# A change to a kernel

A Trainium2 kernel in raw Bass. Each change is traced through the code before it is run; then its result is given, and at the end why.

## The inputs

From the reference program:

~~~python
kernel_name = 'mk_prb_d1_jaxref_r4_d640e3'
~~~

The reference program's inputs, by name, type and shape:

~~~text
L0_attn_hidden_states: float32 [16, 512, 256]
L0_attn_up_w: float32 [512, 256]
L0_attn_gate_w: float32 [512, 256]
L0_attn_conv_w: float32 [512, 4]
L0_attn_conv_b: float32 [512]
L0_attn_q_w: float32 [64, 512]
L0_attn_k_w: float32 [64, 512]
L0_attn_g_w: float32 [64, 512]
L0_attn_g_b: float32 [64]
L0_attn_tau_w: float32 [64, 512]
L0_attn_tau_b: float32 [64]
L0_attn_ig_w1: float32 [16, 512]
L0_attn_ig_w2: float32 [512, 16]
L0_attn_ig_b2: float32 [512]
L0_attn_residual_weight: float32 [512]
L0_attn_norm_weight: float32 [512]
L0_attn_down_w: float32 [256, 512]
L0_ffn_w1_w: float32 [1024, 256]
L0_ffn_w1_s: float32 [1024]
L0_ffn_w2_w: float32 [1024, 256]
L0_ffn_w2_s: float32 [1024]
L0_ffn_h1_w: float32 [1024, 1024]
L0_ffn_h1_s: float32 [1024]
L0_ffn_h2_w: float32 [1024, 1024]
L0_ffn_h2_s: float32 [1024]
L0_ffn_w3_w: float32 [256, 1024]
L0_ffn_w3_s: float32 [256]
~~~

## The kernel

This version passes the check below. Parts that the changes do not touch are left out, as marked.

~~~python
# ... lines 1 to 3 stand in the diff
from concourse import mybir
F32 = mybir.dt.float32
F32R = mybir.dt.float32r
ALU = mybir.AluOpType
ACT = mybir.ActivationFunctionType
P = 128
B, T, H = 16, 512, 256
DI, K, R, W = 512, 64, 16, 4
F = 1024
CH = 128
NC = 2
N = CH * NC
HALVES = T // N
HB, DB, FB = H // P, DI // P, F // P
LEVELS = 7
UP = CH // 2
MOVING = 3 * CH // 2
STEP = (32, 8, 2)
# ... lines 22 to 37 stand in the diff
    e = (np.cos(np.pi * (np.arange(400) + 0.5) / 400) + 1) / 2
    c = np.polynomial.Chebyshev.fit(e, np.log1p(e) / e, LOG_DEG, domain=[0, 1])
    return [float(x) for x in c.convert(kind=np.polynomial.Polynomial).coef]
class Signal:
    def __init__(self, sem, per_half, primed=0):
        self.sem, self.n, self.primed = sem, per_half, primed
    def at(self, half, k=None):
        seq, place = half
        k = self.n if k is None else k
        return seq * (HALVES * self.n) + (place * self.n + k + self.primed)
class SeqSignal:
    def __init__(self, sem, per_seq):
        self.sem, self.n = sem, per_seq
    def at(self, seq, k=None):
        return seq * self.n + (self.n if k is None else k)
def layer_program(nc, x, stage_w, ig1t, ig2t, convw, convb, projb, resw, normw, s1, s2, sh1, sh2, s3, ident,
                  masks, out):
    ctx = ExitStack()
    with ctx:
        def sb(name, shape, dt=F32):
            return ctx.enter_context(nc.sbuf_tensor(name, shape, dt))
        def sig(name, per_half, primed=0):
# ... lines 60 to 62 left out
        def sem(name):
            return ctx.enter_context(nc.semaphore(name))
        def at_same_place(name, shape, dt, place):
            return nc.alloc_sbuf_tensor_at(name, shape, dt, offset=place)
# ... lines 67 to 72 left out
        wwhole_place = next_place()
        wwhole = sb("wwhole", [P, len(WHOLE), STAGE], F32R)
        whi = sb("whi", [P, len(SPLIT), STAGE], F32R)
        wlo = sb("wlo", [P, len(SPLIT), STAGE], F32R)
        combs = sb("combs", [P, HB, 2, R], F32R)
        ig1w = sb("ig1w", [P, DB, R])
        ig2s = sb("ig2s", [ZK, DI], F32R)
        convw_s = sb("convw_s", [P, DB, W])
        convb_s = sb("convb_s", [P, DB])
        projb_s = sb("projb_s", [P, 1])
        projb_half = sb("projb_half", [P, 1])
        resw_s = sb("resw_s", [P, DB])
        normw_s = sb("normw_s", [P, DB])
        s1_s, s2_s = sb("s1_s", [P, FB]), sb("s2_s", [P, FB])
        sh1_s, sh2_s = sb("sh1_s", [P, FB]), sb("sh2_s", [P, FB])
        s3_s = sb("s3_s", [P, H])
        ident_s = sb("ident_s", [P, P])
        pair_mask = sb("pair_mask", [P, UP])
        in_block = [sb(f"in_block{m}", [P, CH // m]) for m in (2, 8, 32)]
        sub_block = [sb(f"sub_block{m}", [P, 4]) for m in (2, 8)]
# ... lines 93 to 98 stand in the diff
        xin = sb("xin", [P, HALVES, NC, H])
        lie_off(7)
        xnth, xntl = sb("xnth", [P, HB, N], F32R), sb("xntl", [P, HB, N], F32R)
# ... lines 102 to 110 stand in the diff
        raw = sb("raw", [P, 2, 2, N])
        xbuf = sb("xbuf", [P, DB, W - 1 + N])
        shift = sb("shift", [P, DB, N])
        lie_off(7)
        parth, partl = sb("parth", [P, DB, N], F32R), sb("partl", [P, DB, N], F32R)
        sgate = sb("sgate", [P, DB, N])
        zs = sb("zs", [ZK, N], F32R)
        v = sb("v", [P, NC, DI])
        small = sb("small", [P, UP + 8 * CH])
        work = sb("work", [P, DB * N + NC * H + N])
        tanhv = work[:, 0:NC * DI].rearrange("p (c d) -> p c d", c=NC)
        lev_k = [work[:, i * CH:(i + 1) * CH] for i in range(3)]
        lev_q = [work[:, 3 * CH + 2 * MOVING + UP:4 * CH + 2 * MOVING + UP],
                 work[:, 3 * CH:3 * CH + MOVING], work[:, 3 * CH + MOVING:3 * CH + 2 * MOVING]]
        lev_1 = work[:, 3 * CH + 2 * MOVING:3 * CH + 2 * MOVING + UP]
        near = work[:, CH:3 * CH + 2 * MOVING + UP]
# ... lines 127 to 132 stand in the diff
        kdq = sb("kdq", [P, N], F32R)
        kd, qhl = kdq[:].rearrange("p (c a k) -> p c a k", c=NC, a=2), kdq[:]
        state_low, state = mixed[0:K, 0:DI], mixed[0:K, DI:2 * DI]
        stats = sb("stats", [P, NC, 6])
# ... lines 137 to 142 stand in the diff
        fb = [ctx.enter_context(nc.psum_tensor(f"fb{i}", [P, 512], F32)) for i in range(4)]
        abx = ctx.enter_context(nc.psum_tensor("ab", [P, 4, 512], F32))
# ... lines 145 to 155 stand in the diff
        up_mm, z_mm, l1_mm, gate_mm = sig("up_mm", 2), sig("z_mm", 1), sig("l1_mm", FB), sig("gate_mm", 2)
        xt_mm, ig_mm, pr_mm, dg_mm = sig("xt_mm", NC), sig("ig_mm", NC), sig("pr_mm", 1), sig("dg_mm", 1)
# ... lines 158 to 160 left out
        rs_mm, ln_mm, w3_mm = sig("rs_mm", 1), sig("ln_mm", 1, 1), sig("w3_mm", 1, 1)
# ... lines 162 to 184 left out
        msq_d, fin_d, stat_d, var_d, xn_d, ln_lo = (sig("msq_d", 1, 1), sig("fin_d", 5, 5), sig("stat_d", 3, 3),
# ... lines 186 to 189 left out
        q_s, k_s, bsum, t1, t2, t3, t4, t5 = (small[:, UP + i * CH:UP + (i + 1) * CH] for i in range(8))
        pair_q, kg = small[:, 0:UP + CH], t4
# ... lines 192 to 204 stand in the diff
        def later(ap, m, r):
            return ap.rearrange("p (s t) -> p s t", t=4 * m)[:, :, (r + 1) * m:]
        def streamed(ap, m, r):
            first, n = (0, 3, 5)[r] * CH // 4, (3 - r) * CH // 4
            return ap[..., first:first + n].rearrange("p (s t) -> p s t" if len(ap.shape) == 2 else "p c (s t) -> p c s t", t=(3 - r) * m)
        def rounds(engine):
            return nc.Fori(0, B - 1, engines=[engine.engine], hint_back_edge=True)
        block = ctx.enter_context(nc.Block())
# ... lines 213 to 230 stand in the diff
                if i < 2:
                    sp.wait_ge(w3_mm.sem, w3_mm.at((seq, p - 1)))
                else:
                    used, m_used = LOADS[i - 2]
                    mm = {"w1": l1_mm, "h1": h1_mm, "h2": h2_mm}[used]
                    sp.wait_ge(mm.sem, mm.at(me, m_used + 1))
                if name == "w3":
                    src, dst = stage_w[CHUNKS.index(f"w3{m}")], stream[:, i % 2, :]
                else:
                    first, n = CHUNKS.index(name + "0"), 4 if name == "w1" else FB
                    src = stage_w[first:first + n, :, m * P:(m + 1) * P].rearrange("k p o -> p k o")
                    dst = stream[:, i % 2, 0:n * P].rearrange("p (k o) -> p k o", k=n)
                sp.dma_start(dst, src).then_inc(stream_in[i % 2], 16)
            def half(seq, p, last, exact):
                me = (seq, p)
                if not (last and p == HALVES - 1):
                    if p == 0:
                        sp.wait_ge(x_out[1], seq * 16 + 16)
                        sp.dma_start(xin[:, 1, :, :], x[seq * HALVES + 1]).then_inc(x_in[1], 16)
                    else:
# ... lines 251 to 258 stand in the diff
                with rounds(sp) as seq:
                    for p in range(HALVES):
                        half(seq, p, False, exact)
                for p in range(HALVES):
                    half(B - 1, p, True, exact)
            sp.wait_ge(flag_dve, 2)
            inexact_weights = sp.value_load(general[0:1, 0:1])
# ... lines 266 to 271 stand in the diff
        @block.gpsimd
        def _(pool):
            pool.memset(minus_half[:], -0.5).then_inc(prep_pool, 1)
            pool.memset(ones[:], 1.0).then_inc(prep_pool, 1)
            pool.memset(xbuf[:], 0.0).then_inc(prep_pool, 1)
            pool.memset(later_k[:], 1.0).then_inc(prep_pool, 1)
            pool.wait_ge(prep_pool, 1)
            def normalise(me):
                pool.wait_ge(var_d.sem, var_d.at(me))
                pool.tensor_tensor(rstd[:], varp[:], minus_half[:], ALU.pow).then_inc(rstd_d.sem, 1)
            def half(seq, p, last):
                me = (seq, p)
                pool.wait_ge(qk_ev.sem, qk_ev.at(me, 2 * NC))
                pool.tensor_tensor(k_sq[:], k_s, k_s, ALU.mult).then_inc(ksq_d.sem, 1)
                pool.wait_ge(ss_d.sem, ss_d.at(me))
                pool.tensor_tensor(rkn[:], ssk[:], minus_half[:], ALU.pow).then_inc(rkn_d.sem, 1)
                if not (last and p == HALVES - 1):
                    normalise(me)
                pool.wait_ge(msq_d.sem, msq_d.at(me))
                pool.tensor_tensor(rms[:], msq[:], minus_half[:], ALU.pow).then_inc(rms_d.sem, 1)
# ... lines 292 to 298 left out
        def _(pe):
# ... lines 300 to 308 left out
            def ffn_weight(exact, name, k, m):
# ... lines 310 to 316 left out
                return stream[:, LOADS.index((name, m)) % 2, k * P:(k + 1) * P]
            def loaded(exact, me, name, m):
                if not exact:
# ... lines 320 to 342 stand in the diff
                    pe.wait_ge(kd_lo.sem, kd_lo.at(me[0]))
                for h in range(HB):
# ... lines 345 to 357 stand in the diff
                    pe.matmul(ab[2][0:R, 0:N], combs[:, k, 0, :], xl[:, k, :], start=False, stop=False)
                pe.matmul(ab[2][0:Z, 0:N], both[1], xh[:, 1, :], start=False, stop=True).then_inc(z_mm.sem, 1)
                for b in range(2):
                    pe.wait_ge(o_d.sem, o_d.at(prev, b + 1))
                    for m in (2 * b, 2 * b + 1):
                        pairs = []
                        for k in range(HB):
                            pairs += three(*split_w("up", k, m * P, (m + 1) * P, DI), xh[:, k, :], xl[:, k, :])
                        mm = wide(ab[b][:, (m % 2) * N:(m % 2 + 1) * N], pairs)
                    mm.then_inc(up_mm.sem, 1)
                def layer1(m):
# ... lines 369 to 372 left out
                    elif m >= 4:
                        pe.wait_ge(l1_d.sem, l1_d.at(me, m - 3))
                    loaded(exact, me, "w1", m)
# ... lines 376 to 381 stand in the diff
                    mm.then_inc(l1_mm.sem, 1)
                def gate(b):
                    if b == 0:
                        pe.wait_ge(z_lo.sem, z_lo.at(me))
                    else:
                        pe.wait_ge(fin_d.sem, fin_d.at(prev))
                    for m in (2 * b, 2 * b + 1):
                        pairs = []
                        for k in range(HB):
# ... lines 391 to 405 stand in the diff
                        input_gate(0)
                    layer1(m)
                for c in range(NC):
                    pe.wait_ge(x_ev.sem, x_ev.at(me))
                    for d in range(DB):
                        mm = pe.transpose(ab[c][:, d * P:(d + 1) * P], xbuf[:, d, W - 1 + c * CH:W - 1 + (c + 1) * CH], ident_s[:])
                    mm.then_inc(xt_mm.sem, 1)
                input_gate(1)
# ... lines 414 to 419 stand in the diff
                        lo = j * DI + k * P
# ... lines 421 to 426 stand in the diff
                    for k in range(FB):
# ... lines 428 to 430 left out
                        for m in range(outs):
                            wb = ffn_weight(exact, name, k, m)
                            mm = wide(fb[m // 2][:, (m % 2) * N:(m % 2 + 1) * N], [(wb, a) for a in parts(exact, ih[:, k, :], il[:, k, :])],
# ... lines 434 to 537 left out
                for c in range(NC):
# ... lines 539 to 543 left out
                    mm = wide(ab[3][:, c * H:(c + 1) * H], pairs)
                mm.then_inc(dn_mm.sem, 1)
                pe.wait_ge(sqsum_d.sem, sqsum_d.at(me))
                pe.wait_ge(gelu2_d.sem, gelu2_d.at(me, 4))
                for c in range(NC):
                    mm = pe.matmul(fb[1][:, c:c + 1], sqsum[:, c * CH:(c + 1) * CH], ones[:, 0:1], start=True, stop=True)
                mm.then_inc(rs_mm.sem, 1)
# ... lines 551 to 559 stand in the diff
            pe.wait_ge(flag_dve, 2)
            inexact_weights = pe.value_load(general[0:1, 0:1])
# ... lines 562 to 566 left out
        def _(act):
            def ln_high(me):
                act.wait_ge(ln_mm.sem, ln_mm.at(me))
# ... lines 570 to 596 stand in the diff
                        act.wait_ge(halo_d.sem, halo_d.at(prev))
                    act.activation(xbuf[:, 2 * b:2 * b + 2, W - 1:], ab[b][:].rearrange("p (d t) -> p d t", d=2), ACT.Copy).then_inc(x_ev.sem, 1)
                    act.wait_ge(x_ev.sem, x_ev.at(me, b + 1))
                    for d in (2 * b, 2 * b + 1):
                        act.activation(shift[:, d, :], xbuf[:, d, 0:N], ACT.Identity, bias=convb_s[:, d:d + 1],
                                       scale=convw_s[:, d, 0:1]).then_inc(tap0.sem, 1)
                act.wait_ge(z_mm.sem, z_mm.at(me))
                for part in (0, 2):
                    act.activation(zs[Z * part:Z * (part + 1), :], ab[2][0:Z, 0:N], ACT.Copy).then_inc(z_ev.sem, 1)
                def high(src, dst, b, done):
                    act.activation(dst[:, 2 * b:2 * b + 2, :], src, ACT.Copy).then_inc(done.sem, 1)
# ... lines 608 to 613 stand in the diff
                    if m >= 4:
                        act.wait_ge(l1_d.sem, l1_d.at(me, m - 3))
                    act.activation(silu1[:, m % 4, :], fb[m % 4][:, 0:N], ACT.Silu, scale=s1_s[:, m:m + 1]).then_inc(silu_d.sem, 1)
# ... lines 617 to 619 left out
                def gate(b):
                    act.wait_ge(gate_mm.sem, gate_mm.at(me, b + 1))
                    act.activation(sgate[:, 2 * b:2 * b + 2, :], ab[2 + b][:].rearrange("p (d t) -> p d t", d=2), ACT.Silu).then_inc(gate_ev.sem, 1)
# ... lines 623 to 646 stand in the diff
                                   scale=0.5).then_inc(qk_ev.sem, 1)
                act.preload_act_table_set("natural_log_exp_and_others")
# ... lines 649 to 651 left out
                for c in range(NC):
                    act.activation(k_s[rows(c), :], ab[2][K:P, c * CH:(c + 1) * CH], ACT.Copy).then_inc(qk_ev.sem, 1)
# ... lines 654 to 698 left out
                for b in range(4):
# ... lines 700 to 704 left out
                    if b == 0:
                        act.wait_ge(att_d.sem, att_d.at(me))
                        act.activation(att[:, 1, :], att[:, 1, :], ACT.Copy, scale=rkn[:, 1:2]).then_inc(att_sc.sem, 1)
                        act.activation(atth[:, 0, :], att[:, 0, :], ACT.Copy, scale=rkn[:, 0:1]).then_inc(att_hi.sem, 1)
                    if b == 2 and p == 0:
                        act.wait_ge(su_mm.sem, su_mm.at(seq))
                        act.activation(state_low, ab[3][rows(1), :], ACT.Copy).then_inc(st_copy.sem, 1)
                if not (last and p == HALVES - 1):
                    ln_high(me)
                act.activation(sq[:], sgate[:], ACT.Square).then_inc(sq_d.sem, 1)
                if p == 0:
# ... lines 716 to 727 stand in the diff
            for s in (o_d, fin_d, msq_d, halo_d, w3_mm):
                dve.sem_inc(s.sem, s.primed)
            def low(dst, src, hi):
                return dve.tensor_tensor(dst, src, hi.bitcast(F32), ALU.subtract)
            def statistics(me):
                seq, p = me
                if p == -1:
                    nxt = 0
                    dve.wait_ge(x_in[0], 16)
                else:
                    nxt = 1 - p
                    dve.wait_ge(x_in[nxt], seq * 16 + (16 if p == 0 else 32))
                for c in range(NC):
                    dve.bn_stats(stats[:, c, :], xin[:, nxt, c, :]).then_inc(stat_d.sem, 1)
            def variances(me):
                for c in range(NC):
                    ag = dve.bn_aggr(mv[:, c, :], stats[:, c, :])
                ag.then_inc(stat_d.sem, 1)
                dve.wait_ge(stat_d.sem, stat_d.at(me, 3))
                dve.tensor_scalar(varp[:], mv[:, :, 1], EPS, None, ALU.add).then_inc(var_d.sem, 1)
            def normalise(me):
                seq, p = me
                nxt = 0 if p == -1 else 1 - p
                dve.wait_ge(rstd_d.sem, rstd_d.at(me))
                for c in range(NC):
                    ts = dve.tensor_scalar(xn[:, c, :], xin[:, nxt, c, :], mv[:, c, 0:1], rstd[:, c:c + 1], ALU.subtract, ALU.mult)
                ts.then_inc(xn_d.sem, 1)
# ... lines 755 to 812 stand in the diff
                    dve.wait_ge(silu_d.sem, silu_d.at(me, m + 1))
                    dve.scalar_tensor_tensor(raw[:, (m // 2) % 2, m % 2, :], fb[m % 4][:, N:2 * N], s2_s[:, m:m + 1],
                                             silu1[:, m % 4, :], ALU.mult, ALU.mult).then_inc(l1_d.sem, 1)
                def hid0(b):
                    dve.wait_ge(hid0_hi.sem, hid0_hi.at(me, b + 1))
                    low(hid0l[:, 2 * b:2 * b + 2, :], raw[:, b % 2, :, :], hid0h[:, 2 * b:2 * b + 2, :]).then_inc(hid0_lo.sem, 1)
                def conv(j):
                    for d in range(DB):
                        if j == 1:
                            dve.wait_ge(tap0.sem, tap0.at(me, d + 1))
                        else:
                            dve.wait_ge(conv_d.sem, conv_d.at(me, (j - 2) * DB + d + 1))
                        dve.scalar_tensor_tensor(shift[:, d, :], xbuf[:, d, j:j + N], convw_s[:, d, j:j + 1], shift[:, d, :],
                                                 ALU.mult, ALU.add).then_inc(conv_d.sem, 1)
                conv(1)
# ... lines 828 to 848 stand in the diff
                    ins.then_inc(gs.sem, 1)
# ... lines 850 to 1043 left out
                if p == 0:
                    dve.wait_ge(st_hi.sem, st_hi.at(seq))
                    low(statel[rows(0), :], state, stateh[rows(0), :])
                    low(statel[rows(1), :], state, stateh[rows(0), :]).then_inc(st_lo.sem, 1)
                dve.wait_ge(rs_mm.sem, rs_mm.at(me))
                dve.tensor_scalar(msq[:], fb[1][:, 0:NC], 1.0 / DI, EPS, ALU.mult, ALU.add).then_inc(msq_d.sem, 1)
                dve.wait_ge(fin_d.sem, fin_d.at(me, 3))
                dve.wait_ge(rms_d.sem, rms_d.at(me))
# ... lines 1052 to 1062 stand in the diff
    from concourse import mybir as _mybir
    from concourse.bass_utils import run_bass_kernel_spmd as _run
    a = {n.removeprefix("L0_"): _np.asarray(v) for n, v in inputs.items()}
    def blocks(w):
# ... lines 1067 to 1070 left out
    up, w3 = a["attn_up_w"], blocks(a["ffn_w3_w"])
# ... lines 1072 to 1080 left out
    masks = _np.zeros((P, LEVELS, UP), _np.float32)
# ... lines 1082 to 1103 left out
    for name, v in arrays.items():
        arrays[name] = v = _np.ascontiguousarray(v)
        args.append(nc.dram_tensor(name, v.shape, _mybir.dt.from_np(v.dtype), kind="ExternalInput").ap())
# ... lines 1107 to 1111 left out
~~~

## The check

Each version is built for the chip and then run in the instruction-level simulator with its race detector on. The run must end, and the outputs must be finite and agree with the reference within bounds. A version can fail by a data race, a semaphore race, a deadlock, NaN or inf, wrong values, a read of memory that it has not written, or a refusal by the build. The simulator fills memory that was never written with NaN and refuses most reads of bytes that still belong to an earlier tile.

## Change 1, to the kernel above

~~~diff
--- before.py
+++ after.py
@@ -1,3 +1,4 @@
+import itertools
 from contextlib import ExitStack
 import concourse.bass as bass
 import numpy as np
@@ -22,16 +23,20 @@
 EPS = 1e-5
 KEPS2 = 1e-24
 STAGE = 1024
-SLOTS = 8
 LOG_DEG = 10
-CHUNKS = (["up"] + [f"w1{k}" for k in range(2)] + [f"w2{k}" for k in range(2)] + ["gate", "proj"]
-          + [f"h1{k}" for k in range(5)] + ["comb"] + [f"h1{k}" for k in range(5, 8)] + ["down"]
-          + [f"h2{k}" for k in range(8)] + ["w30", "w31"])
+CHUNKS = (["up", "comb", "gate"] + [f"{w}{k}" for w in ("w1", "w2") for k in range(2)] + ["proj"]
+          + [f"h1{k}" for k in range(8)] + ["down"] + [f"h2{k}" for k in range(8)] + ["w30", "w31"])
+ROUNDED = ("up", "comb", "gate", "proj", "down")
 Z = 2 * R
 ZB = 3 * Z
 ZK = ZB + 2
-COMB = CHUNKS.index("comb")
 SPLIT = {"up": 0, "gate": 1, "proj": 2, "down": 3}
+ACT_FLAGS = {"first": ("w10", "w11", "w20", "w21"), 0: ("h10",), 1: ("h11",), 2: ("h12",), 3: ("h13",), 4: ("h14",), 5: ("h15",), 6: ("h16",)}
+ACT_LAST = ("h17", "down", "h20", "h22", "h23", "h25", "h26", "w30")
+DVE_ROUNDS = {1: ("h10",), 2: ("h11",), 3: ("h12",), 4: ("h13",), 5: ("h14",), 6: ("h15",), 7: ("h16",)}
+DVE_FLAGS = ("h21", "h24", "h27", "w31")
+DVE_LAST = ("tables", "w10", "w11", "w20", "w21", "h17", "down", "h21", "h20", "h22", "h24", "h23", "h27", "h25", "h26", "w31", "w30")
+ACT_FLAGGED = [name for names in (*ACT_FLAGS.values(), ACT_LAST) for name in names if name != "down"]
 LOADS = [(n, m) for n in ("w1", "h1", "h2") for m in range(FB)] + [("w3", 0), ("w3", 1)]
 WHOLE = {n: i for i, n in enumerate(c for c in CHUNKS if c not in SPLIT and c != "comb")}
 def log1p_ratio():
@@ -93,6 +98,7 @@
         ones = sb("ones", [P, CH])
         minus_half = sb("minus_half", [P, NC])
         stream = at_same_place("stream", [P, 2, STAGE], F32, wwhole_place)
+        wplain = at_same_place("wplain", [P, len(WHOLE), STAGE], F32, wwhole_place)
         inexact = sb("inexact", [P, len(WHOLE)])
         inexact_sum = sb("inexact_sum", [P, 1])
         general = sb("general", [1, 1], mybir.dt.int32)
@@ -102,9 +108,9 @@
         hid0h, hid0l = sb("hid0h", [P, FB, N], F32R), sb("hid0l", [P, FB, N], F32R)
         hid1_place = next_place()
         hid1h, hid1l = sb("hid1h", [P, FB, N], F32R), sb("hid1l", [P, FB, N], F32R)
-        stage_more = at_same_place("stage_more", [P, 2, STAGE], F32, hid1_place)
-        ig2raw = at_same_place("ig2raw", [ZK, DI], F32, hid1_place + 4 * FB * N)
+        stage = at_same_place("stage", [P, 4, STAGE], F32, hid1_place)
         mixed = sb("mixed", [P, 4 * N])
+        ig2raw = mixed[0:ZK, 0:DI]
         silu1 = mixed[:].rearrange("p (a t) -> p a t", a=4)
         mprod = mixed[:, 0:NC * UP].rearrange("p (c u) -> p c u", c=NC)
         ffn = mixed[:, 0:NC * H].rearrange("p (c h) -> p c h", c=NC)
@@ -127,6 +133,7 @@
         sq = work[:, 0:DB * N].rearrange("p (d t) -> p d t", d=DB)
         xn = work[:, DB * N:DB * N + NC * H].rearrange("p (c h) -> p c h", c=NC)
         sqsum = work[:, DB * N + NC * H:]
+        xplain = work[:, DB * N:DB * N + HB * N].rearrange("p (h t) -> p h t", h=HB)
         att = sb("att", [P, NC, CH])
         atth, attl = sb("atth", [P, 2, CH], F32R), sb("attl", [P, 2, CH], F32R)
         stateh, statel = sb("stateh", [P, DI], F32R), sb("statel", [P, DI], F32R)
@@ -137,6 +144,7 @@
         mv = sb("mv", [P, NC, 2])
         varp, rstd = sb("varp", [P, NC]), sb("rstd", [P, NC])
         ssk, rkn = sb("ssk", [P, NC]), sb("rkn", [P, NC])
+        flag_out = stage[:, 0:2, :]
         msq, rms = sb("msq", [P, NC]), sb("rms", [P, NC])
         later_k, earlier_q = sb("later_k", [P, 1]), sb("earlier_q", [P, 1])
         k_sq, nb = sb("k_sq", [P, CH]), sb("nb", [P, 4])
@@ -145,11 +153,12 @@
         ab = [abx[:, i, :] for i in range(4)]
         lev_out = [abx[:, 0:2, 0:CH], abx[:, 2:4, CH:CH + MOVING], abx[:, 0:2, CH:CH + MOVING]]
         pair_out = abx[:, 0:2, CH + MOVING:]
-        const_in = sem("const_in")
-        stage_in = [sem(f"stage_in{i}") for i in range(SLOTS)]
-        prep_act, prep_dve, prep_pe, prep_pool = sem("prep_act"), sem("prep_dve"), sem("prep_pe"), sem("prep_pool")
-        flag_pe, flag_dve, ig2_d = sem("flag_pe"), sem("flag_dve"), sem("ig2_d")
-        block_d = sem("block_d")
+        const_in, late_in = sem("const_in"), sem("late_in")
+        stage_in = {name: sem(f"stage_in_{name}") for name in CHUNKS}
+        rounded_hi, rounded_lo, comb_mm, prep_pool = sem("rounded_hi"), sem("rounded_lo"), sem("comb_mm"), sem("prep_pool")
+        flag_pe, flag_dve, flag_act, ig2_d, xplain_d = sem("flag_pe"), sem("flag_dve"), sem("flag_act"), sem("ig2_d"), sem("xplain_d")
+        block_d, flag_each, zs_one, rounded_whole, projb_d = (sem("block_d"), sem("flag_each"), sem("zs_one"), sem("rounded_whole"),
+                                                              sem("projb_d"))
         stream_in = [sem(f"stream_in{i}") for i in range(2)]
         x_in = [sem(f"x_in{i}") for i in range(HALVES)]
         x_out = [sem(f"x_out{i}") for i in range(HALVES)]
@@ -192,13 +201,19 @@
         nbt = nb[:, 3:4]
         e2, odd = att[:, 0, :], att[:, 1, :]
         vh, vl = (t[:].rearrange("p d t -> p (d t)").rearrange("p (c d) -> p c d", c=NC) for t in (parth, partl))
-        CONSTS = [(ig1w, ig1t), (ig2raw[ZB:ZB + 1, :], ig2t[R:R + 1, :]), (ig2raw[ZB + 1:ZK, :], ig2t[R:R + 1, :]), (convw_s, convw), (convb_s, convb), (projb_s, projb), (resw_s, resw),
-                  (normw_s, normw), (s1_s, s1), (s2_s, s2), (sh1_s, sh1), (sh2_s, sh2), (s3_s, s3), (ident_s, ident),
-                  (pair_mask, masks[:, LEVELS - 1, :])] + [(ig2raw[i * R:(i + 1) * R, :], ig2t[0:R, :]) for i in range(6)]
-        def stage_slot(n):
-            return (sgate[:].rearrange("p d t -> p (d t)"), shift[:].rearrange("p d t -> p (d t)"),
-                    v[:].rearrange("p c d -> p (c d)"), raw[:].rearrange("p a b t -> p (a b t)"), stage_more[:, 0, :], stage_more[:, 1, :],
-                    mixed[:], small[:, 0:STAGE])[n % SLOTS]
+        EARLY = ([(ident_s, ident), (ig1w, ig1t), (convw_s, convw), (convb_s, convb), (ig2raw[ZB:ZB + 1, :], ig2t[R:R + 1, :]),
+                  (ig2raw[ZB + 1:ZK, :], ig2t[R:R + 1, :])] + [(ig2raw[i * R:(i + 1) * R, :], ig2t[0:R, :]) for i in range(6)]
+                 + [(s1_s, s1), (s2_s, s2)])
+        LATE = [(projb_s, projb), (normw_s, normw), (resw_s, resw), (sh1_s, sh1), (sh2_s, sh2), (s3_s, s3),
+                (pair_mask, masks[:, LEVELS - 1, :])]
+        def stage_of(name):
+            if name == "comb":
+                return small[:, 0:STAGE]
+            return stage[:, ("up", "gate", "proj", "down").index(name), :] if name in SPLIT else wplain[:, WHOLE[name], :]
+        def low_bits(name):
+            return stage_of(name).bitcast(mybir.dt.uint16).rearrange("p (o two) -> p o two", two=2)[:, :, 0]
+        def is_rounded(name):
+            return ROUNDED.index(name) + 1
         def rows(c):
             return slice(c * K, (c + 1) * K)
         kx, qs = t3[rows(1), :], small[rows(0), UP + 4 * CH:UP + 6 * CH].rearrange("p (c t) -> p c t", c=NC)
@@ -213,18 +228,17 @@
         @block.sync
         def _(sp):
             sp.sem_inc(x_out[1], 16)
-            loaded = 0
-            for n in range(len(CHUNKS)):
-                if n >= SLOTS:
-                    sp.wait_ge(prep_act, n - SLOTS + 1)
-                    sp.wait_ge(prep_dve, n - SLOTS + 1)
-                sp.dma_start(stage_slot(n), stage_w[n]).then_inc(stage_in[n % SLOTS], 16)
-                if n == 0:
+            early, late = iter(EARLY), iter(LATE)
+            def constants(some, count, landed):
+                for dst, src in itertools.islice(some, count):
+                    sp.dma_start(dst[:], src).then_inc(landed, 16)
+            for n, name in enumerate(CHUNKS):
+                sp.dma_start(stage_of(name), stage_w[n]).then_inc(stage_in[name], 16)
+                if name == "up":
                     sp.dma_start(xin[:, 0, :, :], x[0]).then_inc(x_in[0], 16)
-                for dst, src in CONSTS[loaded:loaded + (1 if n < 4 else 2)] if n else []:
-                    sp.dma_start(dst[:], src).then_inc(const_in, 16)
-                    loaded += 1
-            assert loaded == len(CONSTS)
+                constants(early, 2, const_in)
+                if n >= len(EARLY) // 2:
+                    constants(late, 1, late_in)
             def load_weights(me, i):
                 seq, p = me
                 name, m = LOADS[i]
@@ -251,8 +265,11 @@
                         sp.wait_ge(x_out[0], seq * 16 + 16)
                         sp.dma_start(xin[:, 0, :, :], x[seq * HALVES + HALVES]).then_inc(x_in[0], 16)
                 if not exact:
-                    for i in range(len(LOADS)):
+                    for i in range(FB, len(LOADS)):
                         load_weights(me, i)
+                    if not (last and p == HALVES - 1):
+                        for i in range(FB):
+                            load_weights((seq, p + 1), i)
                 sp.wait_ge(fin_d.sem, fin_d.at(me))
                 sp.dma_start(out[seq * HALVES + p], xin[:, p, :, :]).then_inc(x_out[p], 16)
             def sequences(exact):
@@ -266,6 +283,7 @@
             with sp.If(inexact_weights == 0):
                 sequences(True)
             with sp.Else():
+                sp.wait_ge(l1_mm.sem, l1_mm.at((0, 0)))
                 sequences(False)
             sp.wait_ge(x_out[0], B * 16)
             sp.wait_ge(x_out[1], B * 16 + 16)
@@ -320,23 +338,9 @@
                     seq, p = me
                     i = LOADS.index((name, m))
                     per_half = len(LOADS) // 2
-                    pe.wait_ge(stream_in[i % 2], seq * (16 * HALVES * per_half) + 16 * (p * per_half + i // 2 + 1))
+                    pe.wait_ge(stream_in[i % 2], seq * (16 * HALVES * per_half) + 16 * (p * per_half + i // 2 + 1 - FB // 2))
             def parts(exact, *aps):
                 return aps if exact else tuple(a.bitcast(F32) for a in aps)
-            up, w10 = whi[:, SPLIT["up"], :], wwhole[:, WHOLE["w10"], :]
-            def plain(bank, count):
-                for i in range(count):
-                    w, t = i // 2 % 6 * P, i % 2 * N
-                    pe.matmul(fb[bank][:, 0:N], up[:, w:w + P], w10[:, t:t + N], start=(i == 0), stop=(i == count - 1))
-            pe.wait_ge(prep_act, CHUNKS.index("w10") + 1)
-            plain(3, 34)
-            pe.wait_ge(const_in, 16 * len(CONSTS))
-            pe.wait_ge(stage_in[COMB % SLOTS], 16 * (COMB // SLOTS + 1))
-            for h in range(HB):
-                for d in range(DB):
-                    mm = pe.matmul(ab[0][:, h * R:(h + 1) * R], stage_slot(COMB)[:, d * H + h * P:d * H + (h + 1) * P],
-                                   ig1w[:, d, :], start=(d == 0), stop=(d == DB - 1))
-            mm.then_inc(prep_pe, 1)
             def ln_transpose(me, first=False):
                 pe.wait_ge(xn_d.sem, xn_d.at(me))
                 if not first and me[1] == 0:
@@ -345,13 +349,22 @@
                     for c in range(NC):
                         mm = pe.transpose(ab[2][:, h * N + c * CH:h * N + (c + 1) * CH], xn[:, c, h * P:(h + 1) * P], ident_s[:])
                 mm.then_inc(ln_mm.sem, 1)
+            pe.wait_ge(const_in, 16 * len(EARLY))
+            pe.wait_ge(stage_in["comb"], 16)
+            for h in range(HB):
+                for d in range(DB):
+                    mm = pe.matmul(ab[0][:, h * R:(h + 1) * R], stage_of("comb")[:, d * H + h * P:d * H + (h + 1) * P],
+                                   ig1w[:, d, :], start=(d == 0), stop=(d == DB - 1))
+            mm.then_inc(comb_mm, 1)
             ln_transpose((0, -1), True)
-            plain(2, 96)
-            def half(seq, p, last, exact):
+            def before(seq, p, exact, first=False):
                 me, prev = (seq, p), (seq, p - 1)
                 xh, xl = xnth, xntl
                 pe.wait_ge(ln_hi.sem, ln_hi.at(prev))
                 pe.wait_ge(ln_lo.sem, ln_lo.at(prev))
+                if first:
+                    pe.wait_ge(rounded_hi, is_rounded("comb"))
+                    pe.wait_ge(rounded_lo, is_rounded("comb"))
                 both = [combs[:, k, :, :].rearrange("p a r -> p (a r)") for k in range(HB)]
                 pe.matmul(ab[2][0:Z, 0:N], both[0], xh[:, 0, :], start=True, stop=False)
                 for k in range(HB):
@@ -376,6 +389,9 @@
                     for j, w in enumerate(("w1", "w2")):
                         pairs = []
                         for k in range(HB):
+                            if first:
+                                pairs.append((wplain[:, WHOLE[f"{w}{k}"], m * P:(m + 1) * P], xplain[:, k, :]))
+                                continue
                             wb = ffn_weight(exact, w, k, m)
                             pairs += [(wb, a) for a in parts(exact, xh[:, k, :], xl[:, k, :])]
                         mm = wide(fb[m % 4][:, j * N:(j + 1) * N], pairs)
@@ -391,15 +407,27 @@
                             pairs += three(*split_w("gate", k, m * P, (m + 1) * P, DI), xh[:, k, :], xl[:, k, :])
                         mm = wide(ab[2 + b][:, (m % 2) * N:(m % 2 + 1) * N], pairs)
                     mm.then_inc(gate_mm.sem, 1)
+                if first:
+                    pe.wait_ge(rounded_hi, is_rounded("gate"))
+                    pe.wait_ge(rounded_lo, is_rounded("gate"))
+                    gate(0)
+                    gate(1)
+                    pe.wait_ge(xplain_d, 1)
+                    for k in range(HB):
+                        for w in ("w1", "w2"):
+                            pe.wait_ge(stage_in[f"{w}{k}"], 16)
                 for m in range(4):
                     layer1(m)
-                gate(0)
-                gate(1)
+                if not first:
+                    gate(0)
+                    gate(1)
                 def input_gate(c):
                     if c == 1:
                         pe.wait_ge(gate_ev.sem, gate_ev.at(me))
                     pe.wait_ge(z_lo.sem, z_lo.at(me))
                     pe.matmul(ab[2 + c][:], zs[:, c * CH:(c + 1) * CH], ig2s[:], start=True, stop=True).then_inc(ig_mm.sem, 1)
+                if first:
+                    pe.wait_ge(ig2_d, 3)
                 for m in range(4, FB):
                     if m == FB - 2:
                         pe.wait_ge(gate_ev.sem, gate_ev.at(me, 1))
@@ -414,6 +442,9 @@
                 pe.wait_ge(shift_hi.sem, shift_hi.at(me))
                 pe.wait_ge(shift_lo.sem, shift_lo.at(me))
                 pe.wait_ge(tanh_d.sem, tanh_d.at(me, 1))
+                if first:
+                    pe.wait_ge(rounded_hi, is_rounded("proj"))
+                    pe.wait_ge(rounded_lo, is_rounded("proj"))
                 for j in range(2):
                     pairs = []
                     for k in range(DB):
@@ -421,6 +452,8 @@
                         pairs += three(whi[:, SPLIT["proj"], lo:lo + P], wlo[:, SPLIT["proj"], lo:lo + P], parth[:, k, :], partl[:, k, :])
                     mm = wide(ab[2][:, j * N:(j + 1) * N], pairs)
                 mm.then_inc(pr_mm.sem, 1)
+            def after(seq, p, last, exact):
+                me = (seq, p)
                 def hidden_first(name, ih, il, done, in_hi, in_lo, outs=2):
                     for m in range(outs):
                         loaded(exact, me, name, m)
@@ -551,9 +584,12 @@
             def sequences(exact):
                 with rounds(pe) as seq:
                     for p in range(HALVES):
-                        half(seq, p, False, exact)
-                for p in range(HALVES):
-                    half(B - 1, p, True, exact)
+                        after(seq, p, False, exact)
+                        before(seq, p + 1, exact)
+                after(B - 1, 0, True, exact)
+                before(B - 1, 1, exact)
+                after(B - 1, 1, True, exact)
+            before(0, 0, True, True)
             pe.wait_ge(prep_pool, 4)
             pe.wait_ge(flag_dve, 1)
             pe.matmul(fb[0][0:1, 0:1], inexact_sum[:], ones[:, 0:1], start=True, stop=True).then_inc(flag_pe, 1)
@@ -570,27 +606,41 @@
                 if me[1] >= 0:
                     act.wait_ge(l1_mm.sem, l1_mm.at(me))
                 act.activation(xnth[:], ab[2][:].rearrange("p (h t) -> p h t", h=HB), ACT.Copy).then_inc(ln_hi.sem, 1)
-            for n, name in enumerate(CHUNKS):
+            def round_high(name):
                 if name == "comb":
-                    act.wait_ge(const_in, 16 * len(CONSTS))
-                    act.wait_ge(prep_pe, 1)
-                    act.activation(combs[:, :, 0, :], ab[0][:, 0:HB * R].rearrange("p (h r) -> p h r", h=HB), ACT.Copy).then_inc(prep_act, 1)
-                    continue
-                if n == COMB + 6:
-                    ln_high((0, -1))
-                act.wait_ge(stage_in[n % SLOTS], 16 * (n // SLOTS + 1))
+                    act.wait_ge(comb_mm, 1)
+                    act.activation(combs[:, :, 0, :], ab[0][:, 0:HB * R].rearrange("p (h r) -> p h r", h=HB), ACT.Copy).then_inc(rounded_hi, 1)
+                    return
+                act.wait_ge(stage_in[name], 16)
                 if name == "down":
+                    act.wait_ge(late_in, 16 * len(LATE))
                     for d in range(DB):
-                        mul = act.activation(whi[:, SPLIT[name], d * H:(d + 1) * H], stage_slot(n)[:, d * H:(d + 1) * H], ACT.Copy,
+                        mul = act.activation(whi[:, SPLIT[name], d * H:(d + 1) * H], stage_of(name)[:, d * H:(d + 1) * H], ACT.Copy,
                                              scale=normw_s[:, d:d + 1])
-                    mul.then_inc(prep_act, 1)
-                elif name in SPLIT:
-                    act.activation(whi[:, SPLIT[name], :], stage_slot(n), ACT.Copy).then_inc(prep_act, 1)
+                    mul.then_inc(rounded_hi, 1)
                 else:
-                    act.activation(wwhole[:, WHOLE[name], :], stage_slot(n), ACT.Copy).then_inc(prep_act, 1)
-            def half(seq, p, last):
+                    act.activation(whi[:, SPLIT[name], :], stage_of(name), ACT.Copy).then_inc(rounded_hi, 1)
+            flagged = [0]
+            def flag(name):
+                i = flagged[0] % 2
+                act.wait_ge(stage_in[name], 16)
+                if flagged[0] == 0:
+                    act.wait_ge(rounded_lo, is_rounded("gate"))
+                if flagged[0] > 1:
+                    act.wait_ge(flag_act, flagged[0] - 1)
+                act.activation(flag_out[:, i, :], low_bits(name), ACT.Copy,
+                               accum_out=inexact[:, WHOLE[name]:WHOLE[name] + 1]).then_inc(flag_act, 1)
+                flagged[0] += 1
+            def before(seq, p, first=False):
                 me, prev = (seq, p), (seq, p - 1)
-                act.preload_act_table_set("silu_and_others")
+                between = {place: names for place, names in ACT_FLAGS.items() if first}
+                def flags(place):
+                    for name in between.get(place, ()):
+                        flag(name)
+                if not first:
+                    act.preload_act_table_set("silu_and_others")
+                else:
+                    act.wait_ge(zs_one, 1)
                 for b in range(2):
                     act.wait_ge(up_mm.sem, up_mm.at(me, b + 1))
                     if b == 0:
@@ -608,6 +658,8 @@
                 def silu(m):
                     if m == 0:
                         act.wait_ge(fin_d.sem, fin_d.at(prev, 3))
+                    if m == 0 and first:
+                        act.wait_ge(ig2_d, 3)
                     act.wait_ge(l1_mm.sem, l1_mm.at(me, m + 1))
                     if m == 2 and p == 1:
                         act.wait_ge(st_lo.sem, st_lo.at(seq))
@@ -623,24 +675,35 @@
                 def input_gate(c):
                     act.wait_ge(ig_mm.sem, ig_mm.at(me, c + 1))
                     act.activation(tanhv[:, c, :], ab[2 + c][:], ACT.Tanh, scale=0.5).then_inc(tanh_d.sem, 1)
+                if first:
+                    flags("first")
+                    round_high("proj")
                 for m in range(4):
                     silu(m)
+                    flags(m)
                 gate(0)
                 hid0(0)
                 act.wait_ge(conv_d.sem, conv_d.at(me))
                 act.activation(shift[:], shift[:], ACT.Silu).then_inc(shift_d.sem, 1)
                 silu(4)
+                flags(4)
                 act.wait_ge(shift_d.sem, shift_d.at(me))
                 act.activation(parth[:], shift[:], ACT.Copy).then_inc(shift_hi.sem, 1)
                 gate(1)
                 input_gate(0)
                 hid0(1)
                 silu(5)
+                flags(5)
                 silu(6)
+                flags(6)
                 silu(7)
                 hid0(2)
                 input_gate(1)
                 hid0(3)
+            def after(seq, p, last):
+                me = (seq, p)
+                def high(src, dst, b, done):
+                    act.activation(dst[:, 2 * b:2 * b + 2, :], src, ACT.Copy).then_inc(done.sem, 1)
                 act.wait_ge(pr_mm.sem, pr_mm.at(me))
                 for c in range(NC):
                     act.activation(t3[rows(c), :], ab[2][K:P, N + c * CH:N + (c + 1) * CH], ACT.Tanh, bias=projb_half[K:P, :],
@@ -716,12 +779,26 @@
                     act.wait_ge(st_sum.sem, st_sum.at(seq))
                     act.activation(stateh[rows(0), :], state, ACT.Copy)
                     act.activation(stateh[rows(1), :], state, ACT.Copy).then_inc(st_hi.sem, 1)
-            act.wait_ge(prep_dve, len(CHUNKS))
+            act.preload_act_table_set("silu_and_others")
+            for name in ("up", "comb", "gate"):
+                round_high(name)
+            act.wait_ge(ln_mm.sem, ln_mm.at((0, -1)))
+            act.activation(xplain, ab[2][:].rearrange("p (h t) -> p h t", h=HB), ACT.Copy).then_inc(xplain_d, 1)
+            ln_high((0, -1))
+            before(0, 0, True)
+            for name in ACT_LAST:
+                if name == "down":
+                    round_high(name)
+                else:
+                    flag(name)
+            act.wait_ge(projb_d, 1)
             with rounds(act) as seq:
                 for p in range(HALVES):
-                    half(seq, p, False)
-            for p in range(HALVES):
-                half(B - 1, p, True)
+                    after(seq, p, False)
+                    before(seq, p + 1)
+            after(B - 1, 0, True)
+            before(B - 1, 1)
+            after(B - 1, 1, True)
         @block.vector
         def _(dve):
             poly = log1p_ratio()
@@ -755,58 +832,46 @@
             def ln_low(me):
                 dve.wait_ge(ln_hi.sem, ln_hi.at(me))
                 low(xntl[:], ab[2][:].rearrange("p (h t) -> p h t", h=HB), xnth[:]).then_inc(ln_lo.sem, 1)
-            flags = hid0l[:].rearrange("p (a f) t -> p a (f t)", a=2)
-            for n, name in enumerate(CHUNKS):
+            def round_low(name):
+                dve.wait_ge(rounded_hi, is_rounded(name))
                 if name == "comb":
-                    dve.wait_ge(const_in, 16 * len(CONSTS))
-                    dve.wait_ge(prep_pe, 1)
-                    dve.wait_ge(prep_act, n + 1)
-                    for blocks, m in zip(in_block, (2, 8, 32)):
-                        red = dve.tensor_reduce(blocks[:], ident_s[:].rearrange("p (g r) -> p g r", r=m), mybir.AxisListType.X, ALU.add)
-                    red.then_inc(block_d, 1)
-                    dve.wait_ge(block_d, 1)
-                    for i in range(2):
-                        dve.tensor_reduce(sub_block[i][:], in_block[i][:].rearrange("p (s r) -> p r s", r=4), mybir.AxisListType.X, ALU.add)
-                    dve.wait_ge(prep_pool, 4)
-                    dve.tensor_scalar(zs[ZB:ZK, :], xbuf[ZB:ZK, 0, 0:N], -1.0, None, ALU.add)
-                    dve.tensor_copy(ig2s[:], ig2raw[:]).then_inc(ig2_d, 1)
-                    dve.wait_ge(ig2_d, 1)
-                    low(ig2s[2 * Z:ZB, :], ig2raw[2 * Z:ZB, :], ig2s[2 * Z:ZB, :])
-                    dve.scalar_tensor_tensor(ig2s[ZB:ZK, :], ig2s[ZB:ZK, :].bitcast(F32), ident_s[ZB:ZK, ZB + 1:ZK], ig2raw[ZB:ZK, :],
-                                             ALU.mult, ALU.subtract)
-                    dve.tensor_scalar(projb_half[:], projb_s[:], 0.5, None, ALU.mult)
-                    low(combs[:, :, 1, :], ab[0][:, 0:HB * R].rearrange("p (h r) -> p h r", h=HB), combs[:, :, 0, :]).then_inc(prep_dve, 1)
-                    statistics((0, -1))
-                    continue
-                if n == COMB + 1:
-                    dve.wait_ge(stat_d.sem, stat_d.at((0, -1), 2))
-                    variances((0, -1))
-                elif n == COMB + 4:
-                    normalise((0, -1))
-                elif n == COMB + 8:
-                    ln_low((0, -1))
-                dve.wait_ge(stage_in[n % SLOTS], 16 * (n // SLOTS + 1))
-                dve.wait_ge(prep_act, n + 1)
-                if name in SPLIT:
-                    if name == "down":
-                        for d in range(DB):
-                            t = slice(d * H, (d + 1) * H)
-                            st = dve.scalar_tensor_tensor(wlo[:, SPLIT[name], t], stage_slot(n)[:, t], normw_s[:, d:d + 1],
-                                                          whi[:, SPLIT[name], t].bitcast(F32), ALU.mult, ALU.subtract)
-                        st.then_inc(prep_dve, 1)
-                    else:
-                        low(wlo[:, SPLIT[name], :], stage_slot(n), whi[:, SPLIT[name], :]).then_inc(prep_dve, 1)
+                    st = low(combs[:, :, 1, :], ab[0][:, 0:HB * R].rearrange("p (h r) -> p h r", h=HB), combs[:, :, 0, :])
+                elif name == "down":
+                    dve.wait_ge(late_in, 16 * len(LATE))
+                    for d in range(DB):
+                        t = slice(d * H, (d + 1) * H)
+                        st = dve.scalar_tensor_tensor(wlo[:, SPLIT[name], t], stage_of(name)[:, t], normw_s[:, d:d + 1],
+                                                      whi[:, SPLIT[name], t].bitcast(F32), ALU.mult, ALU.subtract)
                 else:
-                    if n > 1:
-                        dve.wait_ge(prep_dve, n - 1)
-                    dve.scalar_tensor_tensor(flags[:, n % 2, :], stage_slot(n), 1.0, wwhole[:, WHOLE[name], :].bitcast(F32), ALU.mult,
-                                             ALU.not_equal, accum_out=inexact[:, WHOLE[name]:WHOLE[name] + 1]).then_inc(prep_dve, 1)
-            dve.wait_ge(prep_dve, len(CHUNKS))
-            dve.tensor_reduce(inexact_sum[:], inexact[:], mybir.AxisListType.X, ALU.add).then_inc(flag_dve, 1)
-            dve.wait_ge(flag_pe, 1)
-            dve.tensor_copy(general[:], fb[0][0:1, 0:1]).then_inc(flag_dve, 1)
-            def half(seq, p, last):
+                    st = low(wlo[:, SPLIT[name], :], stage_of(name), whi[:, SPLIT[name], :])
+                st.then_inc(rounded_lo, 1)
+            def round_whole(name):
+                if name in DVE_FLAGS:
+                    dve.wait_ge(stage_in[name], 16)
+                    dve.tensor_reduce(inexact[:, WHOLE[name]:WHOLE[name] + 1], low_bits(name), mybir.AxisListType.X, ALU.max).then_inc(flag_each, 1)
+                    dve.wait_ge(flag_each, DVE_FLAGS.index(name) + 1)
+                else:
+                    dve.wait_ge(flag_act, ACT_FLAGGED.index(name) + 1)
+                dve.tensor_copy(wwhole[:, WHOLE[name], :], wplain[:, WHOLE[name], :]).then_inc(rounded_whole, 1)
+            def tables():
+                for blocks, m in zip(in_block, (2, 8, 32)):
+                    red = dve.tensor_reduce(blocks[:], ident_s[:].rearrange("p (g r) -> p g r", r=m), mybir.AxisListType.X, ALU.add)
+                red.then_inc(block_d, 1)
+                dve.wait_ge(block_d, 1)
+                for i in range(2):
+                    dve.tensor_reduce(sub_block[i][:], in_block[i][:].rearrange("p (s r) -> p r s", r=4), mybir.AxisListType.X, ALU.add)
+            def input_gate_weights():
+                dve.tensor_copy(ig2s[:], ig2raw).then_inc(ig2_d, 1)
+                dve.wait_ge(ig2_d, 1)
+                low(ig2s[2 * Z:ZB, :], ig2raw[2 * Z:ZB, :], ig2s[2 * Z:ZB, :]).then_inc(ig2_d, 1)
+                dve.scalar_tensor_tensor(ig2s[ZB:ZK, :], ig2s[ZB:ZK, :].bitcast(F32), ident_s[ZB:ZK, ZB + 1:ZK], ig2raw[ZB:ZK, :],
+                                         ALU.mult, ALU.subtract).then_inc(ig2_d, 1)
+            def before(seq, p, first=False):
                 me, prev = (seq, p), (seq, p - 1)
+                between = {place: names for place, names in DVE_ROUNDS.items() if first}
+                def round_some(place):
+                    for name in between.get(place, ()):
+                        round_whole(name)
                 def layer1(m):
                     if m >= 4:
                         dve.wait_ge(hid0_lo.sem, hid0_lo.at(me, m // 2 - 1))
@@ -828,21 +893,34 @@
                 dve.wait_ge(z_ev.sem, z_ev.at(me))
                 low(zs[Z:2 * Z, :], ab[2][0:Z, 0:N], zs[0:Z, :]).then_inc(z_lo.sem, 1)
                 conv(2)
+                if first:
+                    input_gate_weights()
                 layer1(0)
                 layer1(1)
+                round_some(1)
                 conv(3)
+                if first:
+                    round_low("proj")
                 layer1(2)
+                round_some(2)
                 layer1(3)
+                round_some(3)
                 hid0(0)
                 layer1(4)
+                round_some(4)
                 dve.wait_ge(shift_hi.sem, shift_hi.at(me))
                 low(partl[:], shift[:], parth[:]).then_inc(shift_lo.sem, 1)
                 layer1(5)
+                round_some(5)
                 hid0(1)
                 layer1(6)
+                round_some(6)
                 layer1(7)
+                round_some(7)
                 hid0(2)
                 hid0(3)
+            def after(seq, p, last):
+                me = (seq, p)
                 step = [0]
                 def done(ins):
                     step[0] += 1
@@ -1052,11 +1130,40 @@
                 for c in range(NC):
                     dve.scalar_tensor_tensor(xin[:, p, c, :], ab[3][:, c * H:(c + 1) * H], rms[:, c:c + 1], xin[:, p, c, :],
                                              ALU.mult, ALU.add).then_inc(fin_d.sem, 1)
+            dve.wait_ge(prep_pool, 4)
+            dve.tensor_scalar(zs[ZB:ZK, :], xbuf[ZB:ZK, 0, 0:N], -1.0, None, ALU.add).then_inc(zs_one, 1)
+            statistics((0, -1))
+            dve.wait_ge(stat_d.sem, stat_d.at((0, -1), 2))
+            variances((0, -1))
+            round_low("up")
+            normalise((0, -1))
+            round_low("comb")
+            round_low("gate")
+            ln_low((0, -1))
+            before(0, 0, True)
+            for name in DVE_LAST:
+                if name == "down":
+                    round_low(name)
+                elif name == "tables":
+                    dve.wait_ge(const_in, 16 * len(EARLY))
+                    tables()
+                    dve.wait_ge(late_in, 16 * len(LATE))
+                    dve.tensor_scalar(projb_half[:], projb_s[:], 0.5, None, ALU.mult).then_inc(projb_d, 1)
+                else:
+                    round_whole(name)
+            dve.wait_ge(flag_each, len(DVE_FLAGS))
+            dve.wait_ge(flag_act, len(ACT_FLAGGED))
+            dve.wait_ge(rounded_whole, len(WHOLE))
+            dve.tensor_reduce(inexact_sum[:], inexact[:], mybir.AxisListType.X, ALU.add).then_inc(flag_dve, 1)
+            dve.wait_ge(flag_pe, 1)
+            dve.tensor_scalar(general[:], fb[0][0:1, 0:1], 1.0, None, ALU.min).then_inc(flag_dve, 1)
             with rounds(dve) as seq:
                 for p in range(HALVES):
-                    half(seq, p, False)
-            for p in range(HALVES):
-                half(B - 1, p, True)
+                    after(seq, p, False)
+                    before(seq, p + 1)
+            after(B - 1, 0, True)
+            before(B - 1, 1)
+            after(B - 1, 1, True)
 def kernel(**inputs):
     import numpy as _np
     import concourse.bacc as _bacc
~~~

### Trace

1. Hunks in order.
- `CHUNKS` reordered; new lists `ROUNDED`, `ACT_FLAGS`, `DVE_ROUNDS`, `DVE_LAST`.
- `wplain`: F32 alias of `wwhole`. `stage` [P,4,STAGE]: alias over `hid1h`/`hid1l`. `ig2raw` moves into `mixed`. `xplain` covers the bytes of `xn`. `flag_out` is `stage[:, 0:2]`.
- One `stage_in` semaphore per chunk, plus `late_in`, `rounded_hi/lo`, `flag_act`, `flag_each`, `xplain_d`, `zs_one`, `projb_d`.
- SP: weights land unthrottled in `stage_of(name)`; constants split into `EARLY` and `LATE`; stream loads shifted.
- PE, ACT, DVE: `half` splits into `before`/`after`; a peeled `before(0, 0, first)` runs ahead of the flag; the loop calls `before(seq, p + 1)`.
- Flags come from `low_bits`; DVE rounds `wwhole` in place.

2. Constant counts. `EARLY` has 6+6+2 = 14 entries, two per chunk over n = 0..6. `LATE` has 7, one per chunk from n = 7. `CHUNKS` has 3+4+1+8+1+8+2 = 27 entries. Both lists drain, so the waits for 224 and 112 are met only by the full set. `stage` takes 16384 bytes, equal to `hid1h` plus `hid1l` (2×8×256×4).

3. Place index p = 2. `at((seq,2),k)` = seq·2n + 2n + k, which equals `at((seq+1,0),k)`. Does a branch on p misfire? `if m == 2 and p == 1` waits `st_lo.at(seq)` and is skipped at p = 2, as at p = 0 before. The rolled counts agree.

4. `xplain` over `xn`. DVE `normalise` writes `xn`, PE transposes it and increments `ln_mm`, and ACT waits `ln_mm.at((0,-1))` before writing `xplain`. PE reads it after `pe.wait_ge(xplain_d, 1)`. The next `normalise` writes `xn` inside DVE `after`, behind `layer1(7)`, which waits `silu_d` 8, itself behind `l1_mm` 8. All PE reads are complete by then.

5. Bank `ab[0]`. The comb matmul writes it; ACT reads after `comb_mm`, DVE after `rounded_hi` 2. PE waits `rounded_hi` and `rounded_lo` at 2 before the up matmuls overwrite it; since counts go up=1, comb=2, this also covers `whi`/`wlo` of "up".

6. Bank `ab[2]` at the start. Readers of the transposes: ACT `xplain`, ACT `ln_high`, DVE `ln_low` after `ln_hi`. PE waits `ln_hi` and `ln_lo`, then writes z. The `xplain` read precedes `ln_high` on ScalarE's strict FIFO queue, and DVE's read follows `ln_hi`, so no two engines meet here.

7. Bank `ab[2]` after z, with the gates moved. The z matmul writes `ab[2][0:Z, 0:N]`. ACT reads it twice (`z_ev`), DVE after `z_ev` (`z_lo`). `gate(0)` begins `pe.wait_ge(z_lo.sem, z_lo.at(me))`, so the overwrite is ordered. Can this earlier wait close a cycle? DVE reaches `z_lo` after `conv(1)`, which needs `tap0`, which needs `up_mm`; ACT needs `zs_one`, given at DVE's start. None depends on the gates. `gate(1)` waits `fin_d.at((0,-1))` = −5+5+5 = 5, the primed value.

8. `ig2raw` in `mixed`, shared with `silu1`. Six plus two DMAs write rows 0..97, counted on `const_in`. DVE reads it in `input_gate_weights` with no own wait on `const_in`. A chain exists: PE waits `const_in` 224, then `comb_mm`, ACT `rounded_hi` 2, DVE `round_low("comb")`. ACT `silu(0)` overwrites only after `ig2_d` 3. Counts: copy 1, then two instructions on disjoint rows, 3 in total. PE waits 3 before `input_gate(0)`. `convw_s` and `s2_s` ride the same chain.

9. `flag_out` against the staged weights. Slot 0 holds "up", slot 1 "gate". First flag: `act.wait_ge(rounded_lo, 3)` covers DVE's reads of both; each `rounded_lo` follows the matching `rounded_hi`, so ACT's own reads are complete too. Flag 0 writes slot 0, flag 1 slot 1, flag 2 waits `flag_act` 1, flag 19 waits 18. `ACT_FLAGGED` has 4+7+7 = 18 names, so the last is flag 17, waiting 16; with 4 `DVE_FLAGS` this makes 22 = 27−5 = `len(WHOLE)`. Every `inexact` column is written before the reduce, behind waits 4, 18, 22.

10. In-place rounding. `h10`..`h16` are rounded after their ACT flag, and PE reads them only after `flag_dve`. `w10`..`w21` are read by PE as `wplain` and rounded in `DVE_LAST`, after DVE `layer1(7)`, so after `l1_mm` 8. A cycle between ACT and DVE? `round_some(1)` needs `flag_act` 5, which ACT gives after `silu(0)`. `round_low("proj")` needs `rounded_hi` 4, given before `silu(0)`. `silu(0)` needs `ig2_d` 3, given before DVE `layer1(0)`. In the tail, h17 is 12, h20 13, w30 18, and ACT's only DVE wait is `projb_d`, given first. The waits resolve.

11. Flag matmul into `fb[0][0:1, 0:1]`. It now follows layer 1; `flag_dve` 1 comes after all DVE `layer1` reads, and ACT's reads precede `silu_d` 8. PE's first `after` write to `fb[0]` follows `flag_dve` 2. `hid1` overwrites `stage` later still: "down" readers finish before the flag. `small` (comb stage) was read before `comb_mm`.

12. New operands. `low_bits` is a uint16 view with step 2, element-aligned in SBUF; the Trainium skill does not say whether `ACT.Copy` takes a uint16 input with an accumulator output. The matmuls on `wplain` and `xplain` are both F32. A sharper point is the memory itself: DMA now writes unrounded F32 into the bytes that F32R matmuls read as `wwhole`, and ACT writes F32 `flag_out` over the F32R `hid1h`. The earlier code staged only into `stage_more` and other buffers, and each `wwhole` chunk is rewritten under its own name before its first F32R read, so printed lines give no refusal. `wplain` and `stage` are written by DMA under their own names before reading.

13. Removed waits. `act.wait_ge(prep_dve, len(CHUNKS))` is replaced by `late_in` (in `round_high("down")`) and `projb_d`. `sub_block` from `tables()` has no increment of its own; DVE's later `dve.wait_ge(rounded_whole, len(WHOLE))`, whose last increments come from DVE copies issued after `tables()`, covers it; the readers stand in left-out lines. `zs_one` orders DVE's read of `xbuf` ahead of ACT's write. Row ZB of `zs` reaches PE through `z_ev`/`z_lo`.

14. Inexact branch. SP waits `l1_mm` 8 before `stream` reuses `wwhole`; it skips the first 8 loads, 4 per slot, matching `- FB // 2`. The values of the general flag depend on unprinted inputs. Loads i = 0,1 for p+1 wait `w3_mm.at((seq,p))`, which PE gives in `after`, and `fin_d` follows: consistent.

15. Weighing. No printed access is unordered and no wait is unreachable. The riskiest new access is `flag_out` over the staged "up"/"gate", closed by `act.wait_ge(rounded_lo, is_rounded("gate"))`. Residual risk lies in the builder's treatment of the uint16 accumulate and in left-out lines. The version is expected to pass.

Verdict before the run: it passes the check (chance of passing: 62 in 100).

### Result

The version passed the check. It also gave the right result on a Trainium2 chip.

## Why change 1 passed

A near version read memory that it had not written, or went out of bounds:

~~~text
RuntimeError: Attempt to read data for sbuf tensor wwhole (id: 6) accessed memory that's potentially conflicting with
  - wplain_50 (line 71, 
~~~

From that version to this one (the hunks that bear on the fault; 4 others are left out):

~~~diff
--- before.py
+++ after.py
@@ -32,10 +32,10 @@
 ZK = ZB + 2
 SPLIT = {"up": 0, "gate": 1, "proj": 2, "down": 3}
-ACT_FLAGS = {"first": ("w20", "w21"), 0: ("h10",), 1: ("h12",), 2: ("h13",), 3: ("h15",), 4: ("h16",), 5: ("h17",)}
-ACT_LAST = ("down", "h20", "h22", "h24", "h26", "w31")
-DVE_FLAGS = {0: ("w10",), 2: ("w11",), 3: ("h11",), 6: ("h14",)}
-DVE_LAST = ("tables", "h21", "down", "h23", "h25", "h27", "w30")
-ACT_FLAGGED, DVE_FLAGGED = (sum(len(names) for names in flags.values()) + len(ends) - 1
-                            for flags, ends in ((ACT_FLAGS, ACT_LAST), (DVE_FLAGS, DVE_LAST[1:])))
+ACT_FLAGS = {"first": ("w10", "w11", "w20", "w21"), 0: ("h10",), 1: ("h11",), 2: ("h12",), 3: ("h13",), 4: ("h14",), 5: ("h15",), 6: ("h16",)}
+ACT_LAST = ("h17", "down", "h20", "h22", "h23", "h25", "h26", "w30")
+DVE_ROUNDS = {1: ("h10",), 2: ("h11",), 3: ("h12",), 4: ("h13",), 5: ("h14",), 6: ("h15",), 7: ("h16",)}
+DVE_FLAGS = ("h21", "h24", "h27", "w31")
+DVE_LAST = ("tables", "w10", "w11", "w20", "w21", "h17", "down", "h21", "h20", "h22", "h24", "h23", "h27", "h25", "h26", "w31", "w30")
+ACT_FLAGGED = [name for names in (*ACT_FLAGS.values(), ACT_LAST) for name in names if name != "down"]
 LOADS = [(n, m) for n in ("w1", "h1", "h2") for m in range(FB)] + [("w3", 0), ("w3", 1)]
 WHOLE = {n: i for i, n in enumerate(c for c in CHUNKS if c not in SPLIT and c != "comb")}
@@ -158,5 +158,6 @@
         rounded_hi, rounded_lo, comb_mm, prep_pool = sem("rounded_hi"), sem("rounded_lo"), sem("comb_mm"), sem("prep_pool")
         flag_pe, flag_dve, flag_act, ig2_d, xplain_d = sem("flag_pe"), sem("flag_dve"), sem("flag_act"), sem("ig2_d"), sem("xplain_d")
-        block_d, flag_each, zs_one = sem("block_d"), sem("flag_each"), sem("zs_one")
+        block_d, flag_each, zs_one, rounded_whole, projb_d = (sem("block_d"), sem("flag_each"), sem("zs_one"), sem("rounded_whole"),
+                                                              sem("projb_d"))
         stream_in = [sem(f"stream_in{i}") for i in range(2)]
         x_in = [sem(f"x_in{i}") for i in range(HALVES)]
@@ -843,7 +846,12 @@
                     st = low(wlo[:, SPLIT[name], :], stage_of(name), whi[:, SPLIT[name], :])
                 st.then_inc(rounded_lo, 1)
-            def flag(name):
-                dve.wait_ge(stage_in[name], 16)
-                dve.tensor_reduce(inexact[:, WHOLE[name]:WHOLE[name] + 1], low_bits(name), mybir.AxisListType.X, ALU.max).then_inc(flag_each, 1)
+            def round_whole(name):
+                if name in DVE_FLAGS:
+                    dve.wait_ge(stage_in[name], 16)
+                    dve.tensor_reduce(inexact[:, WHOLE[name]:WHOLE[name] + 1], low_bits(name), mybir.AxisListType.X, ALU.max).then_inc(flag_each, 1)
+                    dve.wait_ge(flag_each, DVE_FLAGS.index(name) + 1)
+                else:
+                    dve.wait_ge(flag_act, ACT_FLAGGED.index(name) + 1)
+                dve.tensor_copy(wwhole[:, WHOLE[name], :], wplain[:, WHOLE[name], :]).then_inc(rounded_whole, 1)
             def tables():
                 for blocks, m in zip(in_block, (2, 8, 32)):
@@ -861,8 +869,8 @@
             def before(seq, p, first=False):
                 me, prev = (seq, p), (seq, p - 1)
-                between = {place: names for place, names in DVE_FLAGS.items() if first}
-                def flags(place):
+                between = {place: names for place, names in DVE_ROUNDS.items() if first}
+                def round_some(place):
                     for name in between.get(place, ()):
-                        flag(name)
+                        round_whole(name)
                 def layer1(m):
                     if m >= 4:
@@ -889,23 +897,25 @@
                     input_gate_weights()
                 layer1(0)
-                flags(0)
                 layer1(1)
+                round_some(1)
                 conv(3)
                 if first:
                     round_low("proj")
                 layer1(2)
-                flags(2)
+                round_some(2)
                 layer1(3)
-                flags(3)
+                round_some(3)
                 hid0(0)
                 layer1(4)
+                round_some(4)
                 dve.wait_ge(shift_hi.sem, shift_hi.at(me))
                 low(partl[:], shift[:], parth[:]).then_inc(shift_lo.sem, 1)
                 layer1(5)
-                flags(5)
+                round_some(5)
                 hid0(1)
                 layer1(6)
-                flags(6)
+                round_some(6)
                 layer1(7)
+                round_some(7)
                 hid0(2)
                 hid0(3)
@@ -1139,9 +1149,10 @@
                     tables()
                     dve.wait_ge(late_in, 16 * len(LATE))
-                    dve.tensor_scalar(projb_half[:], projb_s[:], 0.5, None, ALU.mult).then_inc(flag_each, 1)
+                    dve.tensor_scalar(projb_half[:], projb_s[:], 0.5, None, ALU.mult).then_inc(projb_d, 1)
                 else:
-                    flag(name)
-            dve.wait_ge(flag_each, DVE_FLAGGED + 1)
-            dve.wait_ge(flag_act, ACT_FLAGGED)
+                    round_whole(name)
+            dve.wait_ge(flag_each, len(DVE_FLAGS))
+            dve.wait_ge(flag_act, len(ACT_FLAGGED))
+            dve.wait_ge(rounded_whole, len(WHOLE))
             dve.tensor_reduce(inexact_sum[:], inexact[:], mybir.AxisListType.X, ALU.add).then_inc(flag_dve, 1)
             dve.wait_ge(flag_pe, 1)
~~~

The weights named in `WHOLE` now land by DMA under the alias `wplain`, an F32 view placed at `wwhole_place`, while the exact path's matmuls read the same bytes under the name `wwhole`. The deciding rule is the check's, and the message shows it for this read: most reads under one tensor's name of bytes that still belong to another are refused.

In the near version DVE's `flag(name)` only reduced `low_bits(name)`; no printed line wrote `wwhole`, and the run stopped on a read of `wwhole` conflicting with `wplain_50`. The message names no instruction; likely the first PE matmul on a `wwhole` chunk after the flag.

This version adds `dve.tensor_copy(wwhole[:, WHOLE[name], :], wplain[:, WHOLE[name], :]).then_inc(rounded_whole, 1)`. It covers every chunk of `WHOLE`: 7 names in `DVE_ROUNDS` and 15 in `DVE_LAST` (17 less "tables" and "down") make 22 = `len(WHOLE)`. Each copy follows its chunk's flag through `flag_act` or `flag_each`, so the low bits are read before rounding. `w10` to `w21` are copied only in `DVE_LAST`, after DVE's `layer1(7)`, when PE's `wplain` reads have ended. `dve.wait_ge(rounded_whole, len(WHOLE))` precedes the first `flag_dve` increment, and PE enters `after` only past `pe.wait_ge(flag_dve, 2)`. The near version on a chip: not run.

The trace in hindsight. Steps 10 and 12 decided it: each `wwhole` chunk is rewritten under its own name before its first F32R read. Step 15 ranked `flag_out` riskiest; the near run points to the `wplain` alias.

Step 9: "flag 19 waits 18" is false; `ACT_FLAGGED` has 18 names, so the last is flag 17, waiting 16, as the step then says. Step 10: "ACT's only DVE wait is `projb_d`, given first" is loose on "first": `tables()` and the `late_in` wait precede it, but no DVE wait of the tail on ACT does, so the step's conclusion holds.

The pass settles the uint16 accumulate doubt of step 12. Steps 3, 13 and 14 rested on left-out lines; which branch ran is not shown.

To carry over. When a change makes a DMA land in an alias placed over another tensor, list every chunk read under the original name, check that each is rewritten under that name, and find the wait that puts each chunk's rewrite ahead of its first read (here the wait on the full count of rewrites). Check also that reads under the alias end before the in-place rewrite.
